# A change to a kernel

A Trainium2 kernel in Tile for eight cores. Each change is traced through the code before it is run; then its result is given, and at the end why.

## The inputs

From the reference program:

~~~python
kernel_name = 'mk_sandwich_d2_jaxref_r8_893c63'
~~~

The reference program's inputs, by name, type and shape, before any split over the cores:

~~~text
L0_attn_x: bfloat16 [4, 512, 256]
L0_attn_A_log: bfloat16 [256, 16]
L0_attn_D: bfloat16 [256]
L0_attn_W_xproj: bfloat16 [96, 256]
L0_attn_W_dt: bfloat16 [256, 64]
L0_attn_b_dt: bfloat16 [256]
L0_ffn_gamma: bfloat16 [256]
L0_ffn_beta: bfloat16 [256]
L0_ffn_weight: bfloat16 [256, 256]
L0_ffn_bias: bfloat16 [256]
L0_ffn_alpha: bfloat16 [256]
L1_attn_W_delta: bfloat16 [256, 128]
L1_attn_W_dt: bfloat16 [128, 256]
L1_attn_b_dt: bfloat16 [256]
L1_attn_W_B: bfloat16 [256, 16]
L1_attn_W_C: bfloat16 [256, 16]
L1_attn_A_log: bfloat16 [256, 16]
L1_attn_D: bfloat16 [256]
L1_ffn_gate_w: bfloat16 [16, 256]
L1_ffn_w1: bfloat16 [16, 176, 256]
L1_ffn_w2: bfloat16 [16, 256, 176]
L1_ffn_w3: bfloat16 [16, 176, 256]
L1_ffn_sw1: bfloat16 [352, 256]
L1_ffn_sw2: bfloat16 [256, 352]
L1_ffn_sw3: bfloat16 [352, 256]
~~~

## The kernel

This version passes the check below.

~~~python
from concourse import mybir
from concourse import replica_groups as rg
from concourse.masks import make_identity
F32 = mybir.dt.float32
BF = mybir.dt.bfloat16
I32 = mybir.dt.int32
HF = mybir.dt.float16
AF = mybir.ActivationFunctionType
ALU = mybir.AluOpType
ET = mybir.EngineType
EPS = 1e-5
NG = 8
SEG = 130
def input_shard_spec():
    return {}
def kernel(tc, ins, outs):
    nc = tc.nc
    V, S, P, T = nc.vector, nc.scalar, nc.gpsimd, nc.tensor
    out = outs[0]
    with (
        tc.sbuf_pool(name="const", bufs=1) as cst,
        tc.sbuf_pool(name="work", bufs=2) as wk,
        tc.psum_pool(name="big", bufs=2) as pbig,
        tc.psum_pool(name="misc", bufs=2) as pmisc,
        tc.psum_pool(name="acc", bufs=2) as pacc,
        tc.manual_schedule(),
    ):
        st_in = [[cst.tile([128, 32], HF, name=f"sti{l}{c}") for c in range(2)] for l in range(2)]
        st_out = [[cst.tile([128, 32], HF, name=f"sto{l}{c}") for c in range(2)] for l in range(2)]
        og = cst.tile([128, 8, 2, 256], BF, name="og")
        WG = [cst.tile([128, 8, 768], BF, name=f"wg{s}") for s in range(3)]
        shared = [st_in[l][c][:] for l in range(2) for c in range(2)] + [og[:]] + [w[:] for w in WG]
        xs2 = cst.tile([128, 2, 256], BF, name="xs2")
        xs = [xs2[:, c, :] for c in range(2)]
        w1n = cst.tile([128, 3, 256], BF, name="w1n")
        w3n = cst.tile([128, 3, 256], BF, name="w3n")
        w2n = cst.tile([128, 2, 384], BF, name="w2n")
        def arms(engines):
            for arm in tc.SwitchCoreId(engines, n=128):
                yield arm.logical, arm.logical % 8, arm.node_id_4
        S.preload_act_table_set("natural_log_exp_and_others")
        x_in = ins["L0_attn_x"]
        for _, r, _n in arms([ET.SP]):
            b, q = r // 2, r % 2
            nc.sync.dma_start(
                out=xs2[:], in_=x_in[b].rearrange("(c q p) d -> q p c d", c=2, q=2)[q]
            )
        def load(shape, src, name, dt=BF):
            t = cst.tile(shape, dt, name=name)
            nc.sync.dma_start(out=t[:], in_=src)
            return t
        def brow(src, name):
            return load([128, 256], src[:].unsqueeze(0).broadcast_to([128, 256]), name)
        wx = load([96, 256], ins["L0_attn_W_xproj"][:, :], "wx")
        wdt0 = load([128, 2, 64], ins["L0_attn_W_dt"][:, :].rearrange("(k p) r -> p k r", p=128), "wdt0")
        al0 = load([128, 2, 16], ins["L0_attn_A_log"][:, :].rearrange("(k p) n -> p k n", p=128), "al0")
        bd0 = load([1, 256], ins["L0_attn_b_dt"][:].unsqueeze(0), "bd0")
        al1 = load([128, 2, 16], ins["L1_attn_A_log"][:, :].rearrange("(k p) n -> p k n", p=128), "al1")
        D0 = brow(ins["L0_attn_D"], "D0")
        fw = load([128, 2, 256], ins["L0_ffn_weight"][:, :].rearrange("(k p) i -> p k i", p=128), "fw")
        gbr = cst.tile([4, 128], BF, name="gbr")
        nc.sync.dma_start(out=gbr[0:2, :], in_=ins["L0_ffn_gamma"][:].rearrange("(k p) -> k p", p=128))
        nc.sync.dma_start(out=gbr[2:4, :], in_=ins["L0_ffn_beta"][:].rearrange("(k p) -> k p", p=128))
        fbias = load([1, 256], ins["L0_ffn_bias"][:].unsqueeze(0), "fbias")
        alpha = brow(ins["L0_ffn_alpha"], "alpha")
        w1f = ins["L1_ffn_w1"][:, :, :].rearrange("e i d -> (e i) d")
        w3f = ins["L1_ffn_w3"][:, :, :].rearrange("e i d -> (e i) d")
        w2, sw1, sw2, sw3 = ins["L1_ffn_w2"], ins["L1_ffn_sw1"], ins["L1_ffn_sw2"], ins["L1_ffn_sw3"]
        for _, r, _n in arms([ET.SP]):
            j0 = r * 384
            nr = min(384, 2816 - j0)
            ns = nr // 128
            nc.sync.dma_start(out=w1n[:, 0:ns, :], in_=w1f[j0:j0 + nr, :].rearrange("(s p) d -> p s d", p=128))
            nc.sync.dma_start(out=w3n[:, 0:ns, :], in_=w3f[j0:j0 + nr, :].rearrange("(s p) d -> p s d", p=128))
            j = j0
            while j < j0 + nr:
                e = j // 176
                je = min((e + 1) * 176, j0 + nr)
                nc.sync.dma_start(
                    out=w2n[:, :, j - j0:je - j0],
                    in_=w2[e, :, j - e * 176:je - e * 176].rearrange("(k p) i -> p k i", p=128),
                )
                j = je
            if ns < 3:
                ms = (3 - ns) * 128
                nc.sync.dma_start(out=w1n[:, ns:3, :], in_=sw1[0:ms, :].rearrange("(s p) d -> p s d", p=128))
                nc.sync.dma_start(out=w3n[:, ns:3, :], in_=sw3[0:ms, :].rearrange("(s p) d -> p s d", p=128))
                nc.sync.dma_start(out=w2n[:, :, nr:384], in_=sw2[:, 0:ms].rearrange("(k p) i -> p k i", p=128))
        wdel = load([128, 2, 128], ins["L1_attn_W_delta"][:, :].rearrange("(k p) r -> p k r", p=128), "wdel")
        wdt1 = load([128, 256], ins["L1_attn_W_dt"][:, :], "wdt1")
        bd1 = load([1, 256], ins["L1_attn_b_dt"][:].unsqueeze(0), "bd1")
        wbc = cst.tile([128, 2, 32], BF, name="wbc")
        nc.sync.dma_start(out=wbc[:, :, 0:16], in_=ins["L1_attn_W_B"][:, :].rearrange("(k p) n -> p k n", p=128))
        nc.sync.dma_start(out=wbc[:, :, 16:32], in_=ins["L1_attn_W_C"][:, :].rearrange("(k p) n -> p k n", p=128))
        D1 = brow(ins["L1_attn_D"], "D1")
        gw = load([16, 256], ins["L1_ffn_gate_w"][:, :], "gw")
        s1n = load([96, 256], sw1[256:352, :], "s1n")
        s3n = load([96, 256], sw3[256:352, :], "s3n")
        s2n = load([128, 2, 96], sw2[:, 256:352].rearrange("(k p) i -> p k i", p=128), "s2n")
        idf = cst.tile([128, 128], F32, name="idf")
        idh = cst.tile([128, 128], HF, name="idh")
        idb = cst.tile([128, 128], BF, name="idb")
        epst = cst.tile([128, 2], F32, name="epst")
        P.memset(epst[:, 0:1], EPS)
        P.memset(epst[:, 1:2], EPS * EPS)
        make_identity(nc, idb[:])
        P.tensor_copy(idh[:], idb[:])
        P.tensor_copy(idf[:], idb[:])
        ones = cst.tile([1, 128], BF, name="ones")
        P.memset(ones[:], 1.0)
        zrow = cst.tile([1, 256], BF, name="zrow")
        P.memset(zrow[:], 0.0)
        NAA = 5
        aas = [cst.tile([128, NG, SEG], F32, name=f"aa{i}") for i in range(NAA)]
        bbs = [cst.tile([128, NG, SEG], HF, name=f"bb{i}") for i in range(NAA)]
        for i in range(NAA):
            P.memset(aas[i][:, :, 0:2], 0.0)
            P.memset(bbs[i][:, :, 0:1], 0.0)
        for l in range(2):
            for c in range(2):
                P.memset(st_in[l][c][:], 0.0)
        def mps(shape, dt=F32):
            return pmisc.tile(shape, dt, name="mps")
        with tc.collective(replica_groups=[list(range(8))], shared_outs=shared, sems=21) as cc:
            sst = {}
            si = 0
            for l in range(2):
                for c in range(2):
                    for g in range(4):
                        sst[l, c, g] = cc.sems[si]
                        si += 1
            s_out = cc.sems[si:si + 4]
            s_w = cc.sems[si + 4]
            for _, r, _n in arms([ET.Pool]):
                for l in range(2):
                    for c in range(2):
                        for g4 in range(4):
                            if r % 2 == 1 or c == 1:
                                cc.wait_inc(sst[l, c, g4], 16, acquire=[st_in[l][c][:, g4 * 8:(g4 + 1) * 8]])
            selE = cst.tile([16, 16, 176], HF, name="selE")
            def rstd_of(var_ap, scale=1.0, eps=0):
                r = wk.tile([128, 1], F32, name="rstd", bufs=8)
                S.activation(r[:], var_ap, AF.Ln, bias=epst[:, eps:eps + 1], scale=scale)
                S.activation(r[:], r[:], AF.Exp, scale=-0.5)
                return r
            def rstd_dve(var_ap):
                k = 0.703952253
                a = wk.tile([128, 1], F32, name="hv", bufs=4)
                b = wk.tile([128, 1], F32, name="hb", bufs=4)
                t = wk.tile([128, 1], F32, name="nt", bufs=4)
                r = wk.tile([128, 1], F32, name="rstd", bufs=8)
                V.tensor_scalar(a[:], var_ap, EPS, 1.0 / (k * k), ALU.add, ALU.mult)
                V.tensor_scalar(b[:], var_ap, EPS, 0.5, ALU.add, ALU.mult)
                V.tensor_scalar(r[:].bitcast(I32), a[:].bitcast(I32), -0.5, float(0x5F1FFFF9), ALU.mult, ALU.add)
                V.scalar_tensor_tensor(t[:], r[:], a[:], r[:], ALU.mult, ALU.mult)
                V.scalar_tensor_tensor(r[:], t[:], 2.38924456, r[:], ALU.subtract, ALU.mult)
                V.scalar_tensor_tensor(t[:], r[:], b[:], r[:], ALU.mult, ALU.mult)
                V.scalar_tensor_tensor(r[:], t[:], 1.5, r[:], ALU.subtract, ALU.mult)
                return r
            def stats(src):
                st = wk.tile([128, 6], F32, name="st", bufs=8)
                mv = wk.tile([128, 2], F32, name="mv", bufs=8)
                V.bn_stats(st[:], src)
                V.bn_aggr(mv[:], st[:])
                return mv
            def transposed(src16, name):
                ps = mps([128, 2, 128], HF)
                for k in range(2):
                    T.transpose(ps[:, k, :], src16[:, k * 128:(k + 1) * 128], idh[:])
                xT = wk.tile([128, 2, 128], HF, name=name, bufs=4)
                S.copy(xT[:], ps[:])
                return xT
            def neg_exp(al, name):
                a = cst.tile([128, 32], F32, name=name)
                S.activation(a[:], al[:].rearrange("p k n -> p (k n)"), AF.Exp)
                return a
            dg = [cst.tile([128, 32, 128], HF, name=f"dg{l}") for l in range(2)]
            wxT = cst.tile([128, 2, 96], BF, name="wxT")
            wdT0 = cst.tile([64, 256], BF, name="wdT0")
            pres = {}
            scr = [[nc.dram_tensor(f"scr{l}{c}", [24, 128], HF) for c in range(2)] for l in range(2)]
            done = 0
            def attn_pre(l, c, x):
                mv = stats(x)
                rs = rstd_of(mv[:, 1:2])
                yield (1.45, 0.65) if l else (0.5, 0.9)
                xh = wk.tile([128, 256], HF, name="xh")
                V.tensor_scalar(xh[:], x, mv[:, 0:1], rs[:], ALU.subtract, ALU.mult)
                xT = transposed(xh, "xT")
                if l == 0:
                    yield (0.2, 1.2)
                    ps = mps([96, 128])
                    for k in range(2):
                        T.matmul(ps[:], wxT[:, k, :], xT[:, k, :], start=(k == 0), stop=(k == 1))
                    pj = wk.tile([96, 128], HF, name="pj")
                    S.copy(pj[:], ps[:])
                    dtp, bc, base, rows = pj[0:64, :], pj[64:96, :], 64, pj[72:96, :]
                else:
                    ps = mps([128, 128])
                    for k in range(2):
                        T.matmul(ps[:], wdel[:, k, :], xT[:, k, :], start=(k == 0), stop=(k == 1))
                    dpt = wk.tile([128, 128], HF, name="dpt")
                    S.copy(dpt[:], ps[:])
                    ps2 = mps([32, 128])
                    for k in range(2):
                        T.matmul(ps2[:], wbc[:, k, :], xT[:, k, :], start=(k == 0), stop=(k == 1))
                    bct = wk.tile([32, 128], HF, name="bct")
                    S.copy(bct[:], ps2[:])
                    dtp, bc, base, rows = dpt[:], bct[:], 0, bct[8:32, :]
                if l == 0:
                    yield (0.5, 0.0)
                BC = [wk.tile([128, 16, 128], HF, name=f"bc{i}") for i in range(2)]
                first = l == 0 and c == 0
                if not first:
                    nc.sync.dma_start(out=scr[l][c][:, :], in_=rows[:])
                    nc.sync.dma_start(
                        out=BC[0][:, 8:16, :], in_=scr[l][c][0:8, :].unsqueeze(0).broadcast_to([128, 8, 128])
                    )
                    nc.sync.dma_start(
                        out=BC[1][:], in_=scr[l][c][8:24, :].unsqueeze(0).broadcast_to([128, 16, 128])
                    )
                wdT = wdT0 if l == 0 else wdt1
                bd = bd0 if l == 0 else bd1
                ps = mps([128, 2, 128])
                for k in range(2):
                    T.matmul(ps[:, k, :], bd[:, k * 128:(k + 1) * 128], ones[:], start=True, stop=False)
                    T.matmul(ps[:, k, :], wdT[:, k * 128:(k + 1) * 128], dtp, start=False, stop=True)
                e = wk.tile([128, 2, 128], F32, name="sp")
                S.activation(e[:], ps[:], AF.Abs)
                S.activation(e[:], e[:], AF.Exp, scale=-1.0)
                S.activation(e[:], e[:], AF.Ln, bias=1.0)
                def bcast(i, g):
                    pb = pbig.tile([128, NG, 128], F32, name="pb")
                    for n in range(NG):
                        row = base + i * 16 + g * NG + n
                        T.matmul(
                            pb[:, n, :], idh[base:base + 32, row:row + 1].broadcast_to([32, 128]), bc,
                            start=True, stop=True,
                        )
                    S.copy(BC[i][:, g * NG:(g + 1) * NG, :], pb[:])
                bcast(0, 0)
                yield (0.33, 4.3) if l else (0.0, 2.6)
                dt = wk.tile([128, 2, 128], HF, name="dt")
                V.scalar_tensor_tensor(dt[:], ps[:], 0.0, e[:], ALU.max, ALU.add)
                u = wk.tile([128, 2, 128], HF, name="u")
                V.tensor_tensor(u[:], dt[:], xT[:], ALU.mult)
                pres[l, c] = p = dict(dt=dt, u=u, B=BC[0], C=BC[1])
                p["ready"] = 1
                yield (0.5, 0.5)
                p["ready"] = 4
                if first:
                    bcast(0, 1)
                    yield (0.0, 0.0)
                    bcast(1, 0)
                    p["c0"] = True
                    yield (0.0, 0.5)
                    bcast(1, 1)
                p["c0"] = p["c"] = True
                yield (0.0, 2.0)
                xn = wk.tile([128, 256], F32, name="xn")
                P.tensor_scalar(xn[:], x, mv[:, 0:1], rs[:], ALU.subtract, ALU.mult)
                dx = wk.tile([128, 256], F32, name="dx")
                P.tensor_tensor(dx[:], xn[:], (D0, D1)[l][:], ALU.mult)
                p["dx"] = dx
            yps = {}
            STG = [(0, 0), (0, 1), (1, 0), (1, 1)]
            def can_prep(i):
                p = pres.get(STG[i // 4])
                return p is not None and p.get("ready", 0) > min(i % 2, 1)
            def prep(i):
                prep_a(i)
                if i != 15:
                    prep_b(i)
            def prep_b(i):
                p = pres[STG[i // 4]]
                k, g = divmod(i % 4, 2)
                bb = bbs[i % NAA]
                (V if i in (0, 1, 4, 8, 12) else P).tensor_tensor(
                    bb[:, :, 2:SEG],
                    p["u"][:, k, :].unsqueeze(1).broadcast_to([128, NG, 128]),
                    p["B"][:, g * NG:(g + 1) * NG, :],
                    ALU.mult,
                )
            def prep_a(i):
                l, c = STG[i // 4]
                p = pres[l, c]
                k, g = divmod(i % 4, 2)
                aa = aas[i % NAA]
                pd = pbig.tile([128, NG, 128], F32, name="pb")
                step = NG if i % 4 else NG // 2
                for n0 in range(0, NG, step):
                    for n in range(n0, n0 + step):
                        T.matmul(pd[:, n, :], dg[l][:, (i % 4) * NG + n, :], p["dt"][:, k, :], start=True, stop=True)
                    S.activation(aa[:, n0:n0 + step, 2:SEG], pd[:, n0:n0 + step, :], AF.Exp)
            def state_in(i):
                l, c = STG[i // 4]
                V.tensor_copy(
                    bbs[i % NAA][:, :, 1:2], st_in[l][c][:, (i % 4) * 8:(i % 4 + 1) * 8].unsqueeze(2)
                )
            def scan(i, h, hh, parts=2):
                l, c = STG[i // 4]
                if i % 4 == 0 and h == 0:
                    yps[l, c] = yp = pacc.tile([128, 256], F32, name="yp")
                    T.matmul(yp[:], zrow[:, 0:128], zrow[:], start=True, stop=False, skip_group_check=True)
                aa, bb = aas[i % NAA], bbs[i % NAA]
                w = slice(h * NG // parts, (h + 1) * NG // parts)
                V.tensor_tensor_scan(
                    hh[:, w, :].rearrange("p n t -> p (n t)"),
                    aa[:, w, :].rearrange("p n t -> p (n t)"),
                    bb[:, w, :].rearrange("p n t -> p (n t)"),
                    0.0, ALU.mult, ALU.add,
                )
            def state_out(i, hh):
                l, c = STG[i // 4]
                w = slice(i % 4 * 8, i % 4 * 8 + 8)
                so = st_out[l][c]
                V.tensor_copy(so[:, w].unsqueeze(2), hh[:, :, SEG - 1:SEG])
                for lg, r, node in arms([ET.Pool]):
                    dc = c if r % 2 == 0 else 1
                    if r % 2 == 0 or c == 0:
                        pi = rg.get_cc_xor_peer_info(lg, 1, node_id_4=node)
                        cc.remote_dma(
                            st_in[l][dc][:, w], so[:, w],
                            remote_sem=sst[l, dc, i % 4], pid=pi.peer_pid,
                            routing_id=pi.peer_routing_id, dma_engine_mask=pi.peer_dma_mask,
                        )
            def readout(i, hh):
                l, c = STG[i // 4]
                k, g = divmod(i % 4, 2)
                yp = yps[l, c]
                hc = wk.tile([128, NG, 128], HF, name="hc", bufs=3)
                (P if i in (2, 10) else V).tensor_tensor(hc[:], hh[:, :, 2:SEG], pres[l, c]["C"][:, g * NG:(g + 1) * NG, :], ALU.mult)
                late.append((i, yp, k, hc))
                if i % 4 == 3 and i != 11:
                    accumulate()
            late = []
            def finish_scans():
                l, c = STG[3]
                hh = wk.tile([128, NG, SEG], HF, name="hh", bufs=3)
                hc = wk.tile([128, NG, 128], HF, name="hc", bufs=3)
                for h in range(2):
                    scan(15, h, hh)
                    w = slice(h * NG // 2, (h + 1) * NG // 2)
                    V.tensor_tensor(
                        hc[:, w, :], hh[:, w, 2:SEG], pres[l, c]["C"][:, NG + h * NG // 2:NG + (h + 1) * NG // 2, :],
                        ALU.mult,
                    )
                    for n in range(h * NG // 2, (h + 1) * NG // 2):
                        T.matmul(
                            yps[l, c][:, 128:256], hc[:, n, :], idh[:], start=False,
                            stop=(n == NG - 1), skip_group_check=True,
                        )
                    if h:
                        state_out(15, hh)
            def accumulate():
                while late:
                    accumulate_one(*late.pop(0))
            def accumulate_one(i, yp, k, hc):
                for n in range(NG):
                    T.matmul(
                        yp[:, k * 128:(k + 1) * 128], hc[:, n, :], idh[:], start=False,
                        stop=(i % 4 == 3 and n == NG - 1), skip_group_check=True,
                    )
            def yout(l, c):
                y = wk.tile([128, 256], F32, name="y")
                V.tensor_tensor(y[:], yps[l, c][:], pres[l, c]["dx"][:], ALU.add)
                return y
            def residual(x, y_ap, name, res, outap=None, rstd=rstd_of):
                mv = stats(y_ap)
                rs = rstd(mv[:, 1:2])
                yield (1.0, 0.65) if rstd is rstd_of else (1.9, 0.0)
                t = wk.tile([128, 256], F32, name="rt")
                V.tensor_scalar(t[:], y_ap, mv[:, 0:1], rs[:], ALU.subtract, ALU.mult)
                if outap is None:
                    xo = wk.tile([128, 256], F32, name=name, bufs=1)
                    V.tensor_tensor(xo[:], t[:], x, ALU.add)
                    res[name] = xo[:]
                else:
                    V.tensor_tensor(outap, t[:], x, ALU.add)
            X = {}
            def ffn(c):
                y = yout(0, c)
                yield from residual(xs[c], y[:], f"x1_{c}", X)
                x = X[f"x1_{c}"]
                mv = stats(x)
                rs = rstd_of(mv[:, 1:2], scale=1.0 + EPS, eps=1)
                yield 1.45, 0.65
                z = wk.tile([128, 256], F32, name="z")
                V.tensor_scalar(z[:], x, mv[:, 0:1], rs[:], ALU.subtract, ALU.mult)
                ps = mps([128, 2, 128])
                for k in range(2):
                    T.transpose(ps[:, k, :], z[:, k * 128:(k + 1) * 128], idf[:])
                aT = wk.tile([128, 2, 128], BF, name="aT")
                for k in range(2):
                    S.activation(aT[:, k, :], ps[:, k, :], AF.Sign, scale=gbf[:, k:k + 1], bias=gbf[:, 2 + k:3 + k])
                fp = mps([128, 256])
                T.matmul(fp[:], ones[:], fbias[:], start=True, stop=False)
                T.matmul(fp[:], aT[:, 0, :], fwT[:, 0, :], start=False, stop=False)
                T.matmul(fp[:], aT[:, 1, :], fwT[:, 1, :], start=False, stop=True)
                yield 0.33, 2.4
                f = wk.tile([128, 256], F32, name="f")
                V.tensor_tensor(f[:], fp[:], alpha[:], ALU.mult)
                yield from residual(x, f[:], f"x2_{c}", X)
                yield from attn_pre(1, c, X[f"x2_{c}"])
            prog = {}
            def moe(c):
                last = c == 1
                rstd = rstd_dve if last else rstd_of
                y = yout(1, c)
                yield from residual(X[f"x2_{c}"], y[:], f"x3_{c}", X, rstd=rstd)
                x = X[f"x3_{c}"]
                mv = stats(x)
                rs = rstd(mv[:, 1:2])
                yield (2.4, 0.0) if last else (1.1, 0.9)
                while done < 16:
                    yield 0.0, 0.3
                if not last:
                    S.preload_act_table_set("silu_and_others")
                xh = wk.tile([128, 256], HF, name="xh")
                V.tensor_scalar(xh[:], x, mv[:, 0:1], rs[:], ALU.subtract, ALU.mult)
                xT = transposed(xh, "xT")
                yield 0.2, 1.6
                gp = mps([128, 16])
                for k in range(2):
                    T.matmul(gp[:], xT[:, k, :], gwT[:, k, :], start=(k == 0), stop=(k == 1))
                order = [r * 3 + s for s in range(3) for r in range(8)] + [24]
                groups = [order[i:i + 4] for i in range(0, 25, 4)]
                acc = pacc.tile([128, 256], F32, name="yp")
                wr = wk.tile([128, 24, 128], BF, name="wr", bufs=2)
                pend = {}
                lag = 1 if last else 2
                def up(gi):
                    gr = groups[gi]
                    nb = len(gr)
                    R = 96 if gr[0] == 24 else 128
                    pab = pbig.tile([128, 2, 4, 128], F32, name="pb")
                    for i, j in enumerate(gr):
                        for m in range(2):
                            for k in range(2):
                                if j < 24:
                                    o = m * 256 + k * 128
                                    lh = WG[j % 3][:, j // 3, o:o + 128]
                                else:
                                    lh = sT[:, m, k, :]
                                T.matmul(pab[0:R, m, i, :], lh, xT[:, k, :], start=(k == 0), stop=(k == 1))
                    sl = wk.tile([128, 4, 128], BF, name="sl", bufs=3)
                    S.activation(sl[0:R, 0:nb, :], pab[0:R, 0, 0:nb, :], AF.Silu)
                    hp = wk.tile([128, 4, 128], BF, name="hp", bufs=5)
                    S.copy(hp[0:R, 0:nb, :], pab[0:R, 1, 0:nb, :])
                    pend[gi] = sl, hp
                def mid(gi):
                    gr = groups[gi]
                    nb = len(gr)
                    R = 96 if gr[0] == 24 else 128
                    sl, hp = pend[gi]
                    (V if last else P).tensor_tensor(hp[0:R, 0:nb, :], sl[0:R, 0:nb, :], hp[0:R, 0:nb, :], ALU.mult)
                    pend[gi] = hp
                def gate(gi):
                    js = [j for j in groups[gi] if j < 22]
                    if js:
                        pw = mps([128, 4, 128])
                        for i, j in enumerate(js):
                            T.matmul(pw[:, i, :], sE[:, j * 128:(j + 1) * 128], wT[:], start=True, stop=True)
                        S.copy(wr[:, gi * 4:gi * 4 + len(js), :], pw[:, 0:len(js), :])
                def weigh(gi):
                    nr = sum(j < 22 for j in groups[gi])
                    hw = None
                    if nr:
                        hw = wk.tile([128, 4, 128], BF, name="hw", bufs=4)
                        (V if last or gi > 2 else P).tensor_tensor(
                            hw[:, 0:nr, :], pend[gi][:, 0:nr, :], wr[:, gi * 4:gi * 4 + nr, :], ALU.mult
                        )
                    pend[gi] = pend[gi], hw
                nd = [0]
                def down(gi):
                    hp, hw = pend.pop(gi)
                    for i, j in enumerate(groups[gi]):
                        if j < 24:
                            src = hw if j < 22 else hp
                            lh, rh = src[:, i, :], WG[j % 3][:, j // 3, 512:768]
                        else:
                            lh, rh = hp[0:96, i, :], s2T[:]
                        T.matmul(acc[:], lh, rh, start=(nd[0] == 0), stop=(nd[0] == 24))
                        nd[0] += 1
                m8 = wk.tile([128, 8], F32, name="m8")
                V.max(m8[:], gp[:])
                nm = wk.tile([128, 1], F32, name="nm")
                V.tensor_scalar(nm[:], m8[:, 0:1], -0.5, None, ALU.mult)
                th = wk.tile([128, 16], F32, name="th")
                S.activation(th[:], gp[:], AF.Tanh, bias=nm[:], scale=0.5)
                up(0)
                yield 0.4, 1.0
                ex = wk.tile([128, 16], F32, name="ex")
                den = wk.tile([128, 16], F32, name="den")
                sm = wk.tile([128, 1], F32, name="sm")
                V.tensor_scalar(den[:], th[:], -1.0, 1.0, ALU.mult, ALU.add)
                V.reciprocal(den[:], den[:])
                mk = wk.tile([128, 16], F32, name="mk")
                V.tensor_scalar(mk[:], gp[:], m8[:, 1:2], None, ALU.is_ge)
                V.scalar_tensor_tensor(ex[:], th[:], 1.0, den[:], ALU.add, ALU.mult, accum_out=sm[:])
                V.reciprocal(sm[:], sm[:])
                w = wk.tile([128, 16], HF, name="w")
                V.scalar_tensor_tensor(w[:], ex[:], sm[:], mk[:], ALU.mult, ALU.mult)
                ps = mps([16, 128], HF)
                T.transpose(ps[:], w[:], idh[:])
                wT = wk.tile([16, 128], HF, name="wT")
                S.copy(wT[:], ps[:])
                sE = selE[:].rearrange("e a b -> e (a b)")
                gate(0)
                up(1)
                yield 0.6, 0.8
                for g in range(7):
                    mid(g)
                    if g < 6:
                        gate(g + 1)
                    if g + 2 < 7:
                        up(g + 2)
                    if g == 6 and last:
                        S.preload_act_table_set("natural_log_exp_and_others")
                    if last:
                        weigh(g)
                    elif g:
                        weigh(g - 1)
                    if g >= lag:
                        down(g - lag)
                    prog[c] = g
                    yield 0.95 * last, 1.3 + 0.7 * (not last)
                if not last:
                    weigh(6)
                for g in range(7 - lag, 7):
                    down(g)
                yield 0.0, 1.0
                yield from residual(
                    x, acc[:], None, X, outap=og[:, 0, c, :], rstd=rstd_of if last else rstd_dve
                )
                for lg, r, node in arms([ET.Pool]):
                    if r:
                        pi = rg.get_cc_xor_peer_info(lg, r, node_id_4=node)
                        cc.remote_dma(
                            og[:, r, c, :], og[:, 0, c, :], remote_sem=s_out[c * 2 + r % 2], pid=pi.peer_pid,
                            routing_id=pi.peer_routing_id, dma_engine_mask=pi.peer_dma_mask,
                        )
                    else:
                        for q in range(2):
                            tot = sum(
                                bin(rg.get_cc_xor_peer_info(lg ^ o, o, node_id_4=node).peer_dma_mask).count("1")
                                for o in range(1, 8) if o % 2 == q
                            )
                            ranks = slice(2, 8, 2) if q == 0 else slice(1, 8, 2)
                            cc.wait_inc(s_out[c * 2 + q], tot, acquire=[og[:, ranks, c, :]])
                ov = out[:, :, :].rearrange("b (c q p) d -> c q p b d", c=2, q=2)
                iv = og[:].rearrange("p (b q) c d -> c q p b d", q=2)
                for _lg, r, _node in arms([ET.SP]):
                    if r == 0:
                        for q in range(2):
                            nc.sync.dma_start(out=ov[c, q], in_=iv[c, q])
            gbf = cst.tile([128, 4], F32, name="gbf")
            fwT = cst.tile([128, 2, 256], BF, name="fwT")
            gwT = cst.tile([128, 2, 16], BF, name="gwT")
            sT = cst.tile([128, 2, 2, 96], BF, name="sT")
            s2T = cst.tile([96, 256], BF, name="s2T")
            wmy = [cst.tile([128, 768], BF, name=f"wmy{s}") for s in range(3)]
            def ffn_weights():
                ps = mps([128, 4], BF)
                T.transpose(ps[:], gbr[:], idb[0:4, 0:4])
                S.copy(gbf[:], ps[:])
                yield 0.0, 0.5
                sgs = []
                for k in range(2):
                    mv = stats(fw[:, k, :])
                    nmu = wk.tile([128, 1], F32, name="nmu")
                    V.tensor_scalar(nmu[:], mv[:, 0:1], -1.0, None, ALU.mult)
                    sg = wk.tile([128, 256], BF, name="sg")
                    S.activation(sg[:], fw[:, k, :], AF.Sign, bias=nmu[:])
                    sgs.append(sg)
                yield 1.5, 1.0
                for k in range(2):
                    ps = mps([128, 2, 128], BF)
                    for i in range(2):
                        T.transpose(ps[:, i, :], sgs[k][:, i * 128:(i + 1) * 128], idb[:])
                    S.copy(fwT[:, :, k * 128:(k + 1) * 128], ps[:])
                    yield 0.0, 1.0
            wtot = [0]
            def moe_weights(s):
                ps = mps([128, 768], BF)
                for k in range(2):
                    T.transpose(ps[:, k * 128:(k + 1) * 128], w1n[:, s, k * 128:(k + 1) * 128], idb[:])
                    T.transpose(ps[:, 256 + k * 128:256 + (k + 1) * 128], w3n[:, s, k * 128:(k + 1) * 128], idb[:])
                    T.transpose(ps[:, 512 + k * 128:512 + (k + 1) * 128], w2n[:, k, s * 128:(s + 1) * 128], idb[:])
                S.copy(wmy[s][:], ps[:])
            def moe_send(piece):
                s, f = divmod(piece, 3)
                f = slice(f * 256, f * 256 + 256)
                wtot[0] += cc.remote_dma_broadcast_einops(
                    WG[s][:, :, f], wmy[s][:, f], remote_sem=s_w, repeat="R p f -> S p R f"
                )
                if piece == 8:
                    cc.wait_inc(s_w, wtot[0], acquire=[w[:] for w in WG])
            def shared_weights():
                ps = mps([128, 2, 16], BF)
                for k in range(2):
                    T.transpose(ps[:, k, :], gw[:, k * 128:(k + 1) * 128], idb[0:16, 0:16])
                S.copy(gwT[:], ps[:])
                yield 0.0, 3.0
                ps = mps([128, 2, 2, 96], BF)
                for m, sn in enumerate((s1n, s3n)):
                    for k in range(2):
                        T.transpose(ps[:, m, k, :], sn[:, k * 128:(k + 1) * 128], idb[0:96, 0:96])
                S.copy(sT[:], ps[:])
                yield 0.0, 3.0
                ps = mps([96, 256], BF)
                for k in range(2):
                    T.transpose(ps[:, k * 128:(k + 1) * 128], s2n[:, k, :], idb[:])
                S.copy(s2T[:], ps[:])
            ps = mps([128, 2, 96], BF)
            for k in range(2):
                T.transpose(ps[:, k, :], wx[:, k * 128:(k + 1) * 128], idb[0:96, 0:96])
            p0 = attn_pre(0, 0, xs[0])
            p1 = attn_pre(0, 1, xs[1])
            next(p0)
            V.tensor_copy(wxT[:], ps[:])
            ps = mps([64, 256], BF)
            for k in range(2):
                T.transpose(ps[:, k * 128:(k + 1) * 128], wdt0[:, k, :], idb[:])
            next(p0)
            V.tensor_copy(wdT0[:], ps[:])
            A0 = neg_exp(al0, "A0")
            for n in range(8):
                V.tensor_scalar(dg[0][:, n, :], idh[:], A0[:, n:n + 1], -1.0, ALU.mult, ALU.mult)
            next(p0)
            P.tensor_copy(selE[:], idh[0:16, 0:16].unsqueeze(2).broadcast_to([16, 16, 176]))
            P.tensor_scalar(A0[:], A0[:], -1.0, 1.0, ALU.mult, ALU.mult)
            def dgs(l, g, A):
                P.tensor_tensor(
                    dg[l][:, g * 8:(g + 1) * 8, :],
                    idh[:].unsqueeze(1).broadcast_to([128, 8, 128]),
                    A[:, g * 8:(g + 1) * 8].unsqueeze(2).broadcast_to([128, 8, 128]),
                    ALU.mult,
                )
            for g in range(1, 4):
                dgs(0, g, A0)
            next(p0)
            next(p1)
            next(p0)
            prep(0)
            next(p0)
            prep_a(1)
            done = 2
            next(p0)
            A1 = cst.tile([128, 32], F32, name="A1")
            def later():
                yield 0.0, 5.0
                S.activation(A1[:], al1[:].rearrange("p k n -> p (k n)"), AF.Exp)
                P.tensor_scalar(A1[:], A1[:], -1.0, 1.0, ALU.mult, ALU.mult)
                yield 0.0, 1.0
                yield from ffn_weights()
                yield from shared_weights()
                for g in range(4):
                    dgs(1, g, A1)
                    yield 0.0, 2.5
            clk = [0.0]
            class Side:
                def __init__(self, gen):
                    self.gen, self.at, self.over = gen, clk[0], False
                def step(self):
                    clk[0] = max(clk[0], self.at)
                    got = next(self.gen, None)
                    if got is None:
                        self.over = True
                    else:
                        clk[0] += got[0]
                        self.at = clk[0] + got[1]
            sides = [Side(p0), Side(p1), Side(later())]
            todo = [lambda: Side(ffn(0)), lambda: Side(ffn(1)), lambda: Side(moe(0))]
            def more(upto):
                nonlocal done
                while done < min(16, upto) and can_prep(done):
                    prep(done)
                    done += 1
            def gap():
                moved = True
                while moved:
                    moved = False
                    for one in sides:
                        if not one.over and one.at <= clk[0]:
                            one.step()
                            moved = True
                            break
            def force():
                live = [one for one in sides if not one.over]
                min(live, key=lambda one: one.at).step()
            for i in range(16):
                ahead = i + (2 if i < 12 else 3)
                while done <= i:
                    force()
                    more(i + 1)
                if i >= 4 and i % 4 == 0:
                    while "dx" not in pres[STG[i // 4 - 1]]:
                        force()
                    sides.insert(0, todo[i // 4 - 1]())
                    sides[0].at = clk[0] + 0.5
                if i == 12:
                    accumulate()
                if i == 4:
                    sides[0].step()
                if i % 4 == 0:
                    state_in(i)
                if i == 15:
                    accumulate()
                    finish_scans()
                    break
                if i == 12:
                    while not can_prep(13):
                        sides[1].step()
                    more(16)
                if i == 13:
                    prep_b(15)
                hh = wk.tile([128, NG, SEG], HF, name="hh", bufs=3)
                parts = 4 if 4 <= i < 12 else 2
                for h in range(parts // 2):
                    if h:
                        gap()
                    scan(i, h, hh, parts)
                    clk[0] += 2.4 / parts
                if i == 1:
                    readout(0, hh0)
                if i > 3:
                    if i != 12:
                        gap()
                    more(ahead)
                for h in range(parts // 2, parts):
                    if h > parts // 2:
                        gap()
                    scan(i, h, hh, parts)
                    if h < parts - 1:
                        clk[0] += 2.4 / parts
                if i % 4 != 3:
                    accumulate()
                state_out(i, hh)
                if 2 <= i < 11:
                    moe_send(i - 2)
                clk[0] += 1.4
                gap()
                more(ahead)
                if i == 0:
                    prep_b(1)
                    hh0 = hh
                    state_in(1)
                    gap()
                    more(3)
                    continue
                while "c" not in pres[STG[i // 4]] and not (i % 2 == 0 and "c0" in pres[STG[i // 4]]):
                    force()
                if i % 4 < 3:
                    state_in(i + 1)
                readout(i, hh)
                clk[0] += 0.6
                gap()
                more(ahead + 1)
                if 1 <= i < 4:
                    moe_weights(i - 1)
            m0, m1 = sides[0], Side(moe(1))
            def m0_to(g):
                while prog.get(0, -1) < g:
                    m0.step()
            sides.insert(0, m1)
            m0_to(3)
            m1.step()
            m1.step()
            m0_to(4)
            m1.step()
            m0_to(5)
            m1.step()
            m0_to(6)
            m1.step()
            m0.step()
            while not all(one.over for one in sides):
                force()
~~~

## The check

Each version is built for the chip and then run in the instruction-level simulator with its race detector on. The run must end, and the outputs must be finite and agree with the reference within bounds. A version can fail by a data race, a semaphore race, a deadlock, NaN or inf, wrong values, a read of memory that it has not written, or a refusal by the build. The simulator fills memory that was never written with NaN and refuses most reads of bytes that still belong to an earlier tile. Tile gives a tile its slot at its first write; tiles of one tag take their slots in the order in which the code first writes them, while other ready work may be reordered; a deadlock over slots is found when the kernel is built. The race detector takes semaphore waits and drains, with what follows from them, as order. Queue order serves between TensorE's matmuls and transposes, except in the row-tile case below; on another engine it does not order a compute instruction's write after an earlier compute instruction's read, whatever the distance. It also counts as data races, when nothing orders them, two engines on one PSUM bank and 32-partition quadrant, reads included; two matmuls from different row tiles of one tiling mode into one bank and quadrant; and two Pool instructions in which different Q7 cores both read or both write the same 16 partitions, the cores being counted from each operand's start partition. A wait on an engine's compute instruction covers its earlier compute instructions. Most reads of SBUF or PSUM bytes last written under another tensor's name are refused, padding included.

## Change 1, to the kernel above

~~~diff
--- before.py
+++ after.py
@@ -378,6 +378,7 @@
                 else:
                     V.tensor_tensor(outap, t[:], x, ALU.add)
             X = {}
+            ready = set()
             def ffn(c):
                 y = yout(0, c)
                 yield from residual(xs[c], y[:], f"x1_{c}", X)
@@ -385,6 +386,8 @@
                 mv = stats(x)
                 rs = rstd_of(mv[:, 1:2], scale=1.0 + EPS, eps=1)
                 yield 1.45, 0.65
+                while "fwT" not in ready:
+                    yield 0.0, 0.2
                 z = wk.tile([128, 256], F32, name="z")
                 V.tensor_scalar(z[:], x, mv[:, 0:1], rs[:], ALU.subtract, ALU.mult)
                 ps = mps([128, 2, 128])
@@ -579,6 +582,8 @@
                     for i in range(2):
                         T.transpose(ps[:, i, :], sgs[k][:, i * 128:(i + 1) * 128], idb[:])
                     S.copy(fwT[:, :, k * 128:(k + 1) * 128], ps[:])
+                    if k:
+                        ready.add("fwT")
                     yield 0.0, 1.0
             wtot = [0]
             def moe_weights(s):
@@ -716,7 +721,7 @@
                 if i == 13:
                     prep_b(15)
                 hh = wk.tile([128, NG, SEG], HF, name="hh", bufs=3)
-                parts = 4 if 4 <= i < 12 else 2
+                parts = 4 if 4 < i < 12 and i != 8 else 2
                 for h in range(parts // 2):
                     if h:
                         gap()
@@ -725,7 +730,7 @@
                 if i == 1:
                     readout(0, hh0)
                 if i > 3:
-                    if i != 12:
+                    if i not in (4, 12):
                         gap()
                     more(ahead)
                 for h in range(parts // 2, parts):
~~~

### Trace

1. Hunks in order.
 - A Python set `ready` is created; no chip state.
 - `ffn` gains `while "fwT" not in ready: yield 0.0, 0.2` between `rs` and `z`; it holds `mv` and `rstd` (8 slots each) across extra yields.
 - `ffn_weights` adds `"fwT"` to the set after the k=1 `S.copy(fwT...)`.
 - `parts` becomes 2 instead of 4 for i=4 and i=8: the scan slices over `aas`, `bbs`, `hh` change.
 - The mid-scan `gap()` goes for i=4. No semaphore, tag or operand type is new.

2. Scan slices. For parts=2, `w` is 0:4 then 4:8 of NG=8, covering all groups once. For i=4 the first loop is `range(1)` and the second `range(1, 2)`, so h=0 and h=1 both run. The `yp` zeroing at h==0 still happens. Segments restart through zeroed `aa[:, :, 0:2]`, so the cut position changes no value. Closed.

3. The clock. Four parts add 1.8 per trip, two parts add 1.2. Emission order follows `clk`, so could weights now be read before they are emitted? Trips 0 to 3 by hand: clk 2.6 at the first gap, `p0` to 4.6, `p1` to 4.0, `later` to 7.8. In i=2 `later` writes A1 (next 10.6). In i=3 it writes `gbf` (next 13.3) and then both `sg` (clk 14.9, next 15.9). `done` is 6.

4. i=4: `ffn(0)` enters at 15.4; its forced step leaves clk 16.4, next 17.05. After the scans clk is 19.0. The gap steps `ffn(0)` (clk 20.45, next 21.1), then `later` writes the k=0 part of `fwT` (next 21.45). After readout clk is 21.05, so nothing is due.

5. i=5: clk 21.65 at the gap. `ffn(0)` is due first, at 21.1, with only half of `fwT` emitted. Does it read the missing half? The set is empty, so it yields to 21.85; `later` then emits k=1 and adds the name. The next gap, at 22.25, lets `ffn(0)` reach the `fwT` matmuls. `gbf` came earlier from the same generator. The guard closes exactly this read.

6. Can the guard spin for ever? In `gap` the yield sets `at` to clk+0.2, so the loop leaves; `force` takes the smallest `at`, so `later` gets its turn. `while not can_prep(13): sides[1].step()` steps only `ffn(1)`, but `ready` was filled in i=5. Closed.

7. `dg[1]` against prep(8) to prep(11). `later`: gwT in i=5 (next 25.85), sT in i=6 (next 29.45), s2T and `dgs(1,0)` late in i=6 (next 33.33), `dgs(1,1)` in i=7 at clk 34.63. `attn_pre(1,0)` emits `dt` at the end of i=7; prep(8) follows and reads rows 0:8, written. In i=8, clk 36.93: the gap emits `dgs(1,2)` before prep(9), which reads rows 8:16. After the scans `dgs(1,3)` is emitted at clk 40.78; then prep(10), and prep(11) in i=9. All reads follow writes. sT, s2T and gwT precede `moe(0)`, which starts at i=12.

8. Slots. `mps` has two; from i=4 on, the tiles held across yields are `fp` and the dt `ps` in the ffn chain, and `gp` in moe. Could two be held with a third wanted? `fp` is read in i=6 before `attn_pre(1,0)` writes its `ps`. That `ps` is read at the end of i=7, before `ffn(1)` begins. `later` copies each tile out before yielding. One slot stays free. The stats tags see two sets from `fw` at i=3 and two from `ffn(0)` before the added `while`, below 8.

9. `pacc`, two `yp` slots: scan(8) takes the slot of `yps[0,0]`, read by `yout` in the forced step at i=4. Scan(12) needs `yps[0,1]` read; `ffn(1)` takes that step in the i=8 mid gap, which stays. `bc0`/`bc1` of (1,1) are written in i=10, after readout(7). No cycle.

10. The tail: prep(12) and prep(13) in i=11, 14 and 15 in i=12. `aas` slot 0 for 15 was last used by scan(10), already emitted. `moe_send(8)` stays at i=10, before the WG reads. `dx` of (1,1) is due at 58.39, in the i=12 gaps, ahead of `moe(1)`.

11. Forecast: the riskiest access is `fwT` in `ffn(0)` at i=5, which really arrives early, and the added `while` holds it until the second copy is emitted. Local ordering is Tile's to generate, and remote transfers keep their places. A pass is expected.

Verdict before the run: it passes the check (chance of passing: 91 in 100).

### Result

The version passed the check.

## Why change 1 passed

A near version read memory that it had not written, or went out of bounds:

~~~text
concourse.bass_interp.WorkerFailure: Worker process crashed during simulation: 7 (exit code 1)
Worker 7 raised RuntimeError: Attempt to read data for sbuf tensor fwT_2556 (id: 63) accessed memory that's partially uninitialized
~~~

From that version to this one:

~~~diff
--- before.py
+++ after.py
@@ -379,4 +379,5 @@
                     V.tensor_tensor(outap, t[:], x, ALU.add)
             X = {}
+            ready = set()
             def ffn(c):
                 y = yout(0, c)
@@ -386,4 +387,6 @@
                 rs = rstd_of(mv[:, 1:2], scale=1.0 + EPS, eps=1)
                 yield 1.45, 0.65
+                while "fwT" not in ready:
+                    yield 0.0, 0.2
                 z = wk.tile([128, 256], F32, name="z")
                 V.tensor_scalar(z[:], x, mv[:, 0:1], rs[:], ALU.subtract, ALU.mult)
@@ -580,4 +583,6 @@
                         T.transpose(ps[:, i, :], sgs[k][:, i * 128:(i + 1) * 128], idb[:])
                     S.copy(fwT[:, :, k * 128:(k + 1) * 128], ps[:])
+                    if k:
+                        ready.add("fwT")
                     yield 0.0, 1.0
             wtot = [0]
~~~

The place most easily broken is `fwT` in `ffn(0)`. With `parts` at 2 and the mid gap skipped for i=4, the side generators are stepped at other clock values, so the code that emits `ffn(0)`'s matmuls on `fwT[:, 0, :]` and `fwT[:, 1, :]` can run before `ffn_weights` has emitted its second copy. Each copy, `S.copy(fwT[:, :, k * 128:(k + 1) * 128], ps[:])`, fills only one half of the last dimension, and both matmuls read all 256 columns.

Tile orders a read after writes that the code has already emitted; a write emitted later cannot feed it. That follows from Tile tracing dependencies in code order, and the near version's message agrees: the tensor `fwT_2556` was "partially uninitialized", which fits one half written. The message names only the tensor, but the code reads `fwT` only in the matmuls of `ffn` and writes it only in the copies of `ffn_weights`, so the pair is those matmuls and the k=1 copy.

The near version differs only by lacking `ready`, the `while "fwT" not in ready` loop and the `ready.add("fwT")` after the k=1 copy. With them, `ffn` yields until both copies are emitted. The loop ends because each yield moves `at` on by 0.2, so `gap` and `force` reach `later`.

On a chip. No chip run of this version is shown, and a pass in the simulator leaves that open.

The trace in hindsight. The forecast was right. Step 5 decided it: at clk 21.65 `ffn(0)`, due at 21.1, comes before `later`, due at 21.45, with only k=0 emitted. The near version's message confirms that half-written state.

Steps 2 and 3 hold: the code adds 2.4/parts after every part but the last, so four parts add 1.8 and two add 1.2. Step 7 is false in its clock. In i=5 it leaves out the 0.33 that `yield 0.33, 2.4` adds after the `fwT` matmuls, so `later` is next due at 26.18 after gwT, not 25.85. The last gap of i=5 then reads `fp` and emits sT at clk 26.18, so sT does not come in i=6, and step 8 is false in saying that `fp` is read in i=6. From there `dgs(1,0)` is emitted in i=6 (next 31.93), `dgs(1,1)` in i=7 at 32.36, `dgs(1,2)` also in i=7 at 34.96, and `dgs(1,3)` in the mid gap of i=8 at 38.26, before prep(9). Step 10's 58.39 should be 58.72. The orders that these steps conclude still hold: every `dg[1]` read follows its write, `fp` is read before `attn_pre(1,0)` writes its `ps`, and `dx` comes in an i=12 gap. The pass agrees that no unwritten read, slot cycle or race followed on this run.

To carry over. When a change alters the clock or gaps that decide in which order generators emit code, check for each tensor filled in pieces that the last piece is emitted before the first full read.
